# A change to a kernel

A Trainium2 kernel in raw Bass. Each change is traced through the code before it is run; then its result is given, and at the end why.

## The inputs

From the reference program:

~~~python
kernel_name = 'mk_flamingo_gated_d2_seqx_r8_786ae6'
~~~

The reference program's inputs, by name, type and shape:

~~~text
x: float32 [16, 56, 128]
ctx_1024: float32 [16, 1500, 128]
mask_BxS2_ff1: float32 [16, 1500]
mask_BxS2_if1: int32 [16, 1500]
g_xattn: float32 [2]
g_ffn: float32 [2]
L0_xattn_wq: float32 [128, 128]
L0_xattn_wk: float32 [128, 128]
L0_xattn_wv: float32 [128, 128]
L0_xattn_ln_gamma: float32 [128]
L0_xattn_ln_beta: float32 [128]
L0_xattn_dense_w: float32 [128, 128]
L0_xattn_dense_b: float32 [128]
L0_ffn_w_gate: float32 [512, 128]
L0_ffn_w_up: float32 [512, 128]
L0_ffn_w_down: float32 [128, 512]
L1_xattn_W_q: float32 [128, 128]
L1_xattn_b_q: float32 [128]
L1_xattn_W_k: float32 [128, 128]
L1_xattn_b_k: float32 [128]
L1_xattn_W_v: float32 [128, 128]
L1_xattn_b_v: float32 [128]
L1_xattn_W_o: float32 [128, 128]
L1_xattn_b_o: float32 [128]
L1_ffn_gate_w: float32 [8, 128]
L1_ffn_w1: float32 [512, 8, 128]
L1_ffn_b1: float32 [8, 512]
L1_ffn_w2: float32 [128, 8, 512]
L1_ffn_b2: float32 [8, 128]
~~~

## The kernel

This version passes the check below. Parts that the changes do not touch are left out, as marked.

~~~python
from contextlib import ExitStack
import concourse.bass as bass
from concourse import mybir
ALU = mybir.AluOpType
ACT = mybir.ActivationFunctionType
AX = mybir.AxisListType
F32 = mybir.dt.float32
BF16 = mybir.dt.bfloat16
I32 = mybir.dt.int32
B, S, D = 16, 56, 128
S2 = 1500
H, DK = 16, 8
T, TK = 12, 125
GT, NG = 4, 3
NT = B // 2
HALF = 64
ND = B * S // 128
COLS = NT * 128
INNER = 512
FC = INNER // 128
E = 8
# ... lines 22 to 26 left out
PAIRW = 2 * S
PW = 32
OTW = 64
# ... lines 30 to 32 left out
EPS_LN, EPS_IN = 1e-5, 1e-6
# ... lines 34 to 76 left out
    i, par = at
# ... lines 78 to 91 left out
    i, par = at
# ... lines 93 to 113 left out
    i, par = at
# ... lines 115 to 121 left out
def loads(b, par, n=1):
    return 8 * n * b + (16 - 8 * par) * n
# ... lines 124 to 135 left out
def build(nc, xh, ctxT, m0, m1, gates, rows, bq, bk, wkv0, wq0, dense0, wg0, wu0, wd0, wq1, wk1, wv1, wo1,
          gatew, w1, b1, w2, b2, bv, ident_in, hmask_in, hmask1_in, pmask_in,
          rank_in, out):
    with ExitStack() as ctx:
        def sb(name, shape, dt=F32):
            return ctx.enter_context(nc.sbuf_tensor(name, shape, dt))
        sems = {}
        def sem(name):
            if name not in sems:
                sems[name] = ctx.enter_context(nc.semaphore(name))
            return sems[name]
        x = sb("x", [128, NT, D])
        xn = sb("xn", [128, NT, D])
        t0 = sb("t0", [128, NT, D])
        att = sb("att", [128, NT, D])
        xT = sb("xT", [128, COLS])
        qT = sb("qT", [128, COLS])
        stats = sb("stats", [128, NT, 6])
        mv = sb("mv", [128, NT, 2])
        sd = sb("sd", [128, NT])
        rstd = sb("rstd", [128, NT])
        ident = sb("ident", [128, 128])
        identb = sb("identb", [128, 128], BF16)
        onesf = sb("onesf", [128, 128])
        hmask = sb("hmask", [128, H])
        hmask1 = sb("hmask1", [128, H])
# ... lines 162 to 165 left out
        eps_ln = sb("eps_ln", [128, 1])
        eps_in = sb("eps_in", [128, 1])
        gate_sb = sb("gate_sb", [128, 4])
        th = sb("th", [128, 4])
        row = sb("row", [128, 4, D])
        GAMMA, BETA, DENSE_B, B_O = range(4)
        gmask = sb("gmask", [128, D])
        bmask = sb("bmask", [128, D])
        wkv = sb("wkv", [128, 2, D])
        wkv_mean = sb("wkv_mean", [128, 2])
        wq0_sb = sb("wq0_sb", [128, D])
        dense_sb = sb("dense_sb", [128, D])
        bq_sb = sb("bq_sb", [128, 1])
        bk_sb = sb("bk_sb", [128, 1])
        wq1_sb = sb("wq1_sb", [128, D])
        wk1_sb = sb("wk1_sb", [128, D])
# ... lines 182 to 188 stand in the diff
        kscale = sb("kscale", [128, B * T])
        kbias = sb("kbias", [128, B * T])
        kept = sb("kept", [128, B])
        anykept = sb("anykept", [128, B])
        cT = [sb(f"cT{n}", [128, S2]) for n in range(2)]
        kvall = sb("kvall", [128, B, KVW])
        hbeta = sb("hbeta", [128, D])
        ks2 = sb("ks2", [128, 2])
        qk = xT
        ss = sb("ss", [128, 2, 2 * GT])
        sdk = sb("sdk", [128, 2, 2 * GT])
        rk = sb("rk", [128, 2, GT, 4])
        arena = sb("arena", [128, 8264])
        KN = arena[:, 0:3072].rearrange("p (s t d) -> p s t d", s=6, t=GT)
        VN = arena[:, 3072:6216].rearrange("p (s t d) -> p s t d", s=6, t=GT)
# ... lines 204 to 216 left out
        spare = sb("spare", [128, 1])
# ... lines 218 to 243 left out
        O = sb("O", [128, 2 * PAIRW])
        rden = sb("rden", [128, 4, 4])
        an = sb("an", [128, D])
        anT = sb("anT", [128, D])
        xe = sb("xe", [128, D])
        seen = sb("seen", [128, 1])
# ... lines 250 to 262 left out
        xd = t0[:, 0:ND, :]
        ps = ctx.enter_context(nc.psum_tensor("ps", [128, 8, 512], F32))
        ps2 = ps[:, :, :].rearrange("p b n -> p (b n)")
        def bank4(k):
            return ps2[:, 512 * k:512 * k + 1024].rearrange("p (t d) -> p t d", t=NT)
        def nd_place(t):
            return (2, KVW * t) if t < 2 else ((t - 2) // 3, KVW * ((t - 2) % 3))
        mixed = nc.dram_tensor("mixed", (B, H * S, DK), F32, kind="Internal").ap()
        x_flat = nc.dram_tensor("x_flat", (B * S, D), F32, kind="Internal").ap()
        pg_flat = nc.dram_tensor("pg_flat", (B * S, E), F32, kind="Internal").ap()
        block = ctx.enter_context(nc.Block())
        def bc(ap, n, shape):
            return ap.unsqueeze(n).broadcast_to(shape)
        def x_of(n):
# ... lines 277 to 288 stand in the diff
                if wait:
# ... lines 290 to 297 stand in the diff
            for dst, src in ((dense_sb[:], dense0), (wgu[:, 0, :], wg0), (wgu[:, 1, :], wu0), (wdn[:], wd0),
                             (mi[0:TK, :], m1), (hmask1[:], hmask1_in), (pmask[:], pmask_in),
                             (bv_sb[:], bv), (bq_sb[:], bq), (bk_sb[:], bk), (wq1_sb[:], wq1), (wk1_sb[:], wk1),
                             (wv1_sb[:], wv1), (wo1_sb[:], wo1), (rank[:], rank_in),
                             (gw_sb[:], gatew), (b2_sb[:], b2)):
                sp.dma_start(dst, src).then_inc(sem("late_in"), 16)
            for par in range(2):
                sp.wait_ge(sem("y_ready"), NG * (B - 1 + par))
                sp.dma_start(cT[par][:], ctxT[:, S2 * par:S2 * par + S2]).then_inc(sem(f"ctx1_in{par}"), 16)
            def mix_out(tiles, done):
                for i in tiles:
                    for par in range(2):
                        sp.dma_start(mixed[2 * i + par].rearrange("(h s) e -> s h e", h=H),
                                     att[HALF * par:HALF * par + S, i, :].rearrange("s (h e) -> s h e", h=H)
                                     ).then_inc(sem(done), 16)
            def mix_in(tiles, done):
                for par in range(2):
                    sp.dma_start(att[HALF * par:HALF * par + S, tiles, :],
                                 mixed.rearrange("(i two) (s j) e -> two s i (j e)", two=2, s=S)[par][:, tiles, :]
                                 ).then_inc(sem(done), 16)
# ... lines 318 to 325 left out
            def load_ctx1(at):
                w, par = 2 * at[0] + at[1], at[1]
                sp.wait_ge(sem("side_ready"), filled(prev(at), "V2"))
                sp.dma_start(cT[par][:], ctxT[:, bass.ds((w + 2) * S2, S2)]).then_inc(sem(f"ctx1_in{par}"), 16)
            def spread(rows, j):
                return rows[1 + j:128:STRIDE, :]
            def stack(b, par, first_pair):
                if first_pair:
                    sp.wait_ge(sem(f"ks{par}_ready"), 1 + par)
                else:
                    sp.wait_ge(sem("sc_ready"), T * (b - 1))
# ... lines 337 to 340 left out
                sp.wait_ge(sem("q_ready"), b + 1)
# ... lines 342 to 353 left out
            def experts(i):
                for par in range(2):
# ... lines 356 to 359 left out
                    sp.dma_start(w1_sb[par], w1[:, bass.ds(e * INNER, INNER)]).then_inc(sem(f"w1_in{par}"), 16)
                    sp.dma_start(b1_sb[par][:], b1[:, bass.ds(e * FC, FC)]).then_inc(sem(f"b1_in{par}"), 16)
                    if not first:
                        sp.wait_ge(sem("down_ready"), 2 * (e - 1))
                    sp.dma_start(w2_sb[par], w2[:, bass.ds(e * INNER, INNER)]).then_inc(sem(f"w2_in{par}"), 16)
            experts(0)
            for ready, count, src, flat, dst, name in (("e_var", NT, x, x_flat, xd, "xd"),
                                                       ("pg_ready", 1, pg, pg_flat, pgd[:], "pgd")):
                sp.wait_ge(sem(ready), count)
                for par in range(2):
                    sp.dma_start(flat.rearrange("(i two s) d -> two s i d", two=2, s=S)[par],
                                 src[HALF * par:HALF * par + S, :, :]).then_inc(sem(name + "_out"), 16)
                sp.wait_ge(sem(name + "_out"), 32)
                sp.dma_start(dst, flat.rearrange("(t p) d -> p t d", p=128)).then_inc(sem(name + "_in"), 16)
            with sp.Fori(1, E // 2) as i:
                experts(i)
            sp.wait_ge(sem("moe_done"), 2 * E)
            sp.dma_start(out.rearrange("b s d -> (b s) d").rearrange("(t p) d -> p t d", p=128),
                         xd).then_inc(sem("out_done"), 16)
            sp.wait_ge(sem("out_done"), 16)
# ... lines 380 to 413 stand in the diff
                    ins = nc.tensor.matmul(ps2[0:TK, 1024 * g + 256 * t:1024 * g + 256 * t + 256],
# ... lines 415 to 439 stand in the diff
                    bank, c = nd_place(t)
                    nc.tensor.matmul(ps[r:r + HALF, bank, c:c + KVW],
                                     qT[:, HALF * b:HALF * b + HALF], kvall[:, b, :], start=True, stop=True)
                    ins = nc.tensor.matmul(ps[r:r + HALF, bank, c:c + D],
                                           qk[:, HALF * b:HALF * b + HALF], hbeta[:], start=False, stop=True,
                                           skip_group_check=True)
                return ins
            def pair(i):
                first = isinstance(i, int) and i == 0
# ... lines 449 to 460 stand in the diff
            in_pairs(pe, pair, B // 2)
            def chain(at, unit, n, bank):
                def has_freed(earlier):
                    name, = names(n, earlier)
                    at0 = at if name in units(at) else prev(at)
                    if bank_of(at0, name) != bank:
# ... lines 467 to 469 left out
                psb = ps[:, bank, :].bitcast(BF16)
                if unit == "AT":
                    pe.wait_ge(sem("mix_in0" if n < 2 else "mix_in1"), 32)
                    return nc.tensor.transpose(ps[:, bank, 0:D], att[:, n, :], ident[:])
                if unit == "DE":
                    has_freed("AT")
                    return nc.tensor.matmul(ps[:, bank, 0:D], rowsT[:, z, :], dense_sb[:], start=True, stop=True)
                if unit == "XT":
                    pe.wait_ge(sem("xq_ready"), n + 1)
                    return nc.tensor.transpose(psb[:, 0:D], xqb[:, z, :], identb[:])
# ... lines 480 to 505 left out
            def fill(at, unit, b, par):
                bank = bank_of(at, unit)
# ... lines 508 to 510 left out
                if unit[0] == "K":
                    k = int(unit[1])
                    if k == 0:
                        if isinstance(b, int) and b == 0:
                            pe.wait_ge(sem("late_in"), LATE)
                        pe.wait_ge(sem(f"ctx1_in{par}"), loads(b, par))
# ... lines 517 to 544 left out
                elif unit == "OT":
                    pe.wait_ge(sem("o_ready"), b + 1)
                    wanted = ident[:].rearrange("p (q n) -> p q n", q=4)
                    for c in range(2):
                        for k in range(2):
                            lhs, at0 = O[:, PAIRW * c + S * k:PAIRW * c + S * k + S], OTW * (2 * c + k) + DK * (1 - k)
# ... lines 551 to 562 left out
            pe.wait_ge(sem("kv_read"), B)
# ... lines 564 to 588 left out
            def scores(at, t, k, first):
                b, par = 2 * at[0] + at[1], at[1]
                n = b * T + t
                if t == 0 and k == 0:
                    pe.wait_ge(sem(f"stacked{par}"), loads(b, par, 2 * STACK))
# ... lines 594 to 653 left out
            def up(e, par, first):
                pe.wait_ge(sem(f"w1_in{par}"), loads(e, par))
# ... lines 656 to 663 left out
            def down(e, par, first):
                pe.wait_ge(sem(f"w2_in{par}"), loads(e, par))
                pe.wait_ge(sem("h_ready"), 8 * e + 8)
                for k in range(2):
                    if not first:
                        pe.wait_ge(sem("moe_done"), 2 * e + k - 3)
                    for t in range(min(4, ND - 4 * k)):
                        for c in range(FC):
                            lhs = hT[:, par, c, 512 * k + 128 * t:512 * k + 128 * t + 128]
# ... lines 673 to 676 left out
            def second_biases():
                pe.wait_ge(sem("pgd_in"), 16)
                pe.wait_ge(sem("pg_ready"), 1)
                nc.tensor.transpose(ps[0:ND * E, 7, 0:128], pgd[:].rearrange("p t e -> p (t e)"),
                                    ident[:]).then_inc(sem("pgT_ps"), 1)
# ... lines 682 to 687 left out
            def pair2(i):
                fixed = isinstance(i, int)
                first, last = fixed and i == 0, fixed and i == E // 2 - 1
# ... lines 691 to 694 left out
                if not last:
                    up(2 * i + 2, 0, False)
                if first:
                    pe.wait_ge(sem("b2_done"), 1)
                down(2 * i + 1, 1, first)
# ... lines 700 to 720 stand in the diff
                if not (first_pair and k < 2):
                    act.wait_ge(sem("ss_ready"), n - 1)
                nc.scalar.activation(SQ[0:TK, k % 2, :], ps2[0:TK, 1024 * g:1024 * g + 1024], ACT.Square,
                                     scale=float(D) ** -0.5).then_inc(sem("sq_ready"), 1)
            def deviation(n, k):
                act.wait_ge(sem("ss_ready"), n + 1)
                nc.scalar.activation(sdk[0:TK, k % 2, :], ss[0:TK, k % 2, :], ACT.Sqrt,
                                     bias=eps_in[0:TK, :]).then_inc(sem("sdk_ready"), 1)
            def values(n, k):
                act.wait_ge(sem("kn_ready"), n + 1)
                act.wait_ge(sem("emc_ready"), n + 1)
                for t in range(GT):
                    c0 = 1024 * (k % NG) + 256 * t + D
                    ins = nc.scalar.activation(VN[0:TK, k, t, 0:D], ps2[0:TK, c0:c0 + D], ACT.Copy,
                                               scale=VN[0:TK, k, t, D + 2:D + 3])
                ins.then_inc(sem("vn_ready"), 1)
# ... lines 737 to 748 stand in the diff
                    for g in range(NG):
# ... lines 750 to 769 stand in the diff
                act.wait_ge(sem("side_ready"), filled(at, unit))
                if g == 0 and not (fixed(b) and b < 2):
                    act.wait_ge(sem("pv_done"), T * (b - 1))
                nc.scalar.copy(Vp[par][0:TK, GT * g:GT * g + GT, :, 1:1 + 2 * DK],
                               ps[0:TK, bank_of(at, unit), :].rearrange("p (t j d) -> p t j d", t=GT, j=NPAIR)
                               ).then_inc(sem("side_free"), 1)
            def key_part1(at, unit, b, par):
# ... lines 777 to 781 left out
                nc.scalar.activation(krest[:, cols], ps[:, bank_of(at, unit), 0:KCW],
                                     ACT.Identity, bias=bk_sb[:]).then_inc(sem("side_free"), 1)
                act.wait_ge(sem("side_free"), emptied(at, unit))
                nc.scalar.copy(KP[par][0][:, cols], krest[:, cols]).then_inc(sem("kp1_ready"), 1)
            def key_part2(b, par):
                act.wait_ge(sem("rest_ready"), KC * (b + 1))
                nc.scalar.copy(KP[par][1][:], krest).then_inc(sem("kp2_ready"), 1)
            def chain(at, unit, n):
                bank, free = bank_of(at, unit), sem(free_of(at, unit))
# ... lines 791 to 794 left out
                if unit in ("AT", "LT"):
                    nc.scalar.copy(rowsT[:, z, :], ps[:, bank, 0:D]).then_inc(free, 1)
                elif unit == "XT":
                    nc.scalar.copy(xqT[:, z, :], psb[:, 0:D]).then_inc(free, 1)
# ... lines 799 to 802 left out
                elif unit == "HT":
                    nc.scalar.copy(hqT[:, z, :, :].rearrange("p c n -> p (c n)"), psb[:, 0:INNER]).then_inc(free, 1)
                elif unit == "Q1":
                    if not (fixed(n) and n < 2):
                        act.wait_ge(sem("q_ready"), 2 * n)
                    nc.scalar.activation(QP[0][:, z, :], ps[:, bank, 0:D], ACT.Identity,
                                         bias=bq_sb[:]).then_inc(sem("qp0_ready"), 1)
# ... lines 810 to 831 left out
            def exponentials(b, par, t, first):
# ... lines 833 to 837 left out
                src = ps[0:TK, 2 * (t % 2):2 * (t % 2) + 2, 0:HQ2]
                nc.scalar.activation(P[t % 2][0:TK, :].rearrange("p (k n) -> p k n", k=2), src, ACT.Exp,
                                     scale=kscale[0:TK, bass.ds(n, 1)],
                                     bias=kbias[0:TK, bass.ds(n, 1)]).then_inc(sem("p_ready"), 1)
            def take_sums(at, b):
                act.wait_ge(sem("pv_done"), T * (b + 1))
                if "OT" in units(prev(at)):
                    act.wait_ge(sem("side_ready"), filled(prev(at), "OT"))
                nc.scalar.copy(O[:], ps[:, 7, 0:2 * PAIRW]).then_inc(sem("o_ready"), 1)
            def mixed_rows(at):
                act.wait_ge(sem("side_ready"), filled(at, "FT"))
                nc.scalar.copy(anT[:], ps[:, 6, 0:D]).then_inc(sem("side_free"), 1)
            def normed_rows(at, n):
                act.wait_ge(sem("side_ready"), filled(at, "ET"))
                nc.scalar.copy(seen[:], eps_ln[:])
                nc.scalar.copy(xT[:, bass.ds(n * D, D)], ps[:, 6, 0:D]).then_inc(sem("side_free"), 1)
# ... lines 854 to 885 left out
            def inner(e, par, first_pair):
                act.wait_ge(sem(f"b1_in{par}"), loads(e, par))
                for u in range(8):
# ... lines 889 to 892 left out
                    nc.scalar.activation(hT[:, par, c, 8 * S * k:8 * S * k + 8 * S], ps[:, u % 4, 0:8 * S],
                                         ACT.Gelu_apprx_tanh,
                                         bias=b1_sb[par][:, c:c + 1]).then_inc(sem("h_ready"), 1)
# ... lines 896 to 900 left out
        def _(pool):
# ... lines 902 to 911 left out
            def keys(b, par, g, first):
# ... lines 913 to 915 left out
                nc.gpsimd.tensor_tensor(VN[0:TK, k, :, D:D + 3], emcat[0:TK, bass.ds(b * T + GT * g, GT), :],
                                        rk[0:TK, k % 2, :, 1:4], ALU.mult).then_inc(sem("emc_ready"), 1)
                pool.wait_ge(sem("kn_ready"), n + 1)
# ... lines 919 to 922 left out
                nc.gpsimd.tensor_tensor(kn, kn, bc(row[0:TK, BETA, :], 1, [TK, GT, D]),
                                        ALU.add).then_inc(sem("kb0_ready"), 1)
# ... lines 925 to 929 left out
            def key_part3(b, par):
                pool.wait_ge(sem("kp2_ready"), b + 1)
                nc.gpsimd.tensor_tensor(KP[par][2][:], krest, KP[par][1][:], ALU.subtract).then_inc(sem("kp3_ready"), 1)
            def parts(n):
# ... lines 934 to 937 left out
                nc.gpsimd.tensor_tensor(QP[2][:, z, :], qrest[:, z, :], QP[1][:, z, :],
                                        ALU.subtract).then_inc(sem("qp_ready"), 1)
            def masked(par, n):
                z = slot(n)
                nc.gpsimd.tensor_tensor(Qb[par][:], bc(QP[0][:, z, HALF * par:HALF * par + S], 1, [128, H, S]),
                                        bc(hmask1[:], 2, [128, H, S]), ALU.mult).then_inc(sem("qb_ready"), 1)
            def queries(b, par, n, at):
                if at is not None:
                    pool.wait_ge(sem("aux_ready"), filled(at, MXS[-1]))
                    pool.wait_ge(sem(f"stacked{par}"), loads(b - 2, par, 2 * STACK))
# ... lines 948 to 955 left out
                ins.then_inc(sem("q_ready"), 1)
            def deviation(n, j):
                z = slot(n)
                pool.wait_ge(sem("c_var"), turn(n, j, 3))
                nc.gpsimd.tensor_tensor(sd[:, z:z + 1], mv[:, z, 1:2], (eps_ln if j else eps_in)[:], ALU.add).then_inc(sem("eps_added"), 1)
                pool.wait_ge(sem("eps_added"), turn(n, j, 3))
                nc.gpsimd.tensor_tensor(rstd[:, z:z + 1], sd[:, z:z + 1], mhalf[:], ALU.pow).then_inc(sem("rstd_ready"), 1)
            def biased(n):
                nc.gpsimd.tensor_tensor(x_of(n), x_of(n), bmask[:], ALU.add).then_inc(sem("bo_added"), 1)
            def last_deviation(n):
                pool.wait_ge(sem("e_var"), n + 1)
                nc.gpsimd.tensor_tensor(sd[:, 2:3], mv[:, 2, 1:2], eps_ln[:], ALU.add).then_inc(sem("e_added"), 1)
                pool.wait_ge(sem("e_added"), n + 1)
                nc.gpsimd.tensor_tensor(rstd[:, 2:3], sd[:, 2:3], mhalf[:], ALU.pow).then_inc(sem("e_rstd"), 1)
# ... lines 970 to 1012 left out
        def _(dve):
            v = nc.vector
            steps = [0]
            def step(ins):
# ... lines 1017 to 1072 stand in the diff
                                AX.X, ALU.add).then_inc(sem("ss_ready"), 1)
            def keys(b, n, k, first_pair):
                g = k % NG
                dve.wait_ge(sem("sdk_ready"), n + 1)
                if not (first_pair and k < 2):
                    dve.wait_ge(sem("emc_ready"), n - 1)
                r = rk[0:TK, k % 2, :, :]
                v.reciprocal(r[:, :, 0:4:3], sdk[0:TK, k % 2, :].rearrange("p (t j) -> p t j", j=2)
# ... lines 1081 to 1083 left out
                y = ps2[0:TK, 1024 * g:1024 * g + 1024].rearrange("p (t n) -> p t n", t=GT)[:, :, 0:D]
                v.tensor_tensor(KN[0:TK, k, :, :], y, bc(r[:, :, 0], 2, [TK, GT, D]),
                                ALU.mult).then_inc(sem("kn_ready"), 1)
            def relu(n, k):
                dve.wait_ge(sem("kb0_ready"), n + 1)
                kn = KN[0:TK, k, :, :]
                v.tensor_scalar(kn, kn, 0.0, EPS_IN, ALU.max, ALU.add).then_inc(sem("kp_ready"), 1)
            def state(b, par):
                dve.wait_ge(sem("kv_done"), NG * (b + 1) + SLOTS)
                dve.wait_ge(sem("ks2_ready"), b + 1)
                kv = ps[:, 6 + par, :]
                v.tensor_tensor(kvall[:, bass.ds(b, 1), 0:D], kv[:, 0:D].unsqueeze(1), gmask[:].unsqueeze(1), ALU.mult)
                v.tensor_tensor(kvall[:, bass.ds(b, 1), D:KVW], hmask[:].unsqueeze(1),
                                bc(kv[:, D + 1:D + 2], 1, [128, 1, H]), ALU.mult).then_inc(sem("kv_read"), 1)
            def pair(i):
                first = isinstance(i, int) and i == 0
                for par in range(2):
                    b = 2 * i + par
# ... lines 1102 to 1112 stand in the diff
            state(B - 2, 0)
            relu(last, SLOTS - 1)
            def nd(t):
                bank, c = nd_place(t)
                return ps[:, bank, c:c + KVW]
            def normalise(tiles):
                for t in tiles:
                    ins = v.tensor_scalar(xn[:, t, 0:H], nd(t)[:, D:KVW], EPS_IN, None, ALU.add)
                step(ins)
                lo, hi = tiles[0], tiles[-1] + 1
                step(v.reciprocal(xn[:, lo:hi, H:2 * H], xn[:, lo:hi, 0:H]))
                for t in tiles:
                    ins = v.tensor_tensor(att[:, t, :].rearrange("p (h d) -> p h d", h=H),
                                          nd(t)[:, 0:D].rearrange("p (h d) -> p h d", h=H),
                                          bc(xn[:, t, H:2 * H], 2, [128, H, DK]), ALU.mult)
# ... lines 1128 to 1131 left out
            def add_beta(lo, hi):
                step(v.tensor_tensor(x[:, lo:hi, :], x[:, lo:hi, :], bc(bmask[:], 1, [128, hi - lo, D]), ALU.add))
# ... lines 1134 to 1160 left out
            def masks():
                v.tensor_scalar(kscale[0:TK, :], keep[0:TK, :], SCALE, None, ALU.mult)
                step(v.tensor_scalar(keep[0:TK, :], keep[0:TK, :], 1.0, None, ALU.subtract))
                v.tensor_tensor(kbias[0:TK, :].rearrange("p (b t) -> p b t", b=B),
                                keep[0:TK, :].rearrange("p (b t) -> p b t", b=B),
                                bc(anykept[0:TK, :], 2, [TK, B, T]), ALU.mult).then_inc(sem("kb_ready"), 1)
# ... lines 1167 to 1175 left out
            def statistics(n, j, src):
                z = slot(n)
                v.bn_stats(stats[:, z, :], src).then_inc(sem("c_stat"), 1)
                dve.wait_ge(sem("c_stat"), turn(n, j, 3))
                pause()
                v.bn_aggr(mv[:, z, :], stats[:, z, :]).then_inc(sem("c_var"), 1)
            def key_rest(b, par, k):
                dve.wait_ge(sem("kp1_ready"), KC * b + (k + 1))
                cols = slice(KCW * k, KCW * k + KCW)
                v.tensor_tensor(krest[:, cols], krest[:, cols], KP[par][0][:, cols],
                                ALU.subtract).then_inc(sem("rest_ready"), 1)
# ... lines 1187 to 1192 left out
            def dense(at, n):
                z = slot(n)
                name, = names(n, "DE")
                src, free = opened(at, name)
                v.tensor_tensor(lin[:, z, :], src, row[:, DENSE_B, :], ALU.add).then_inc(free, 1)
                closed(at, name)
                statistics(n, 0, lin[:, z, :])
            def first_sum(n):
# ... lines 1201 to 1206 left out
                v.scalar_tensor_tensor(x_of(n), lin[:, z, :], rstd[:, z:z + 1], x_of(n), ALU.mult,
                                       ALU.add).then_inc(sem("x1_ready"), 1)
# ... lines 1209 to 1211 left out
            def row_steps(n, j, src):
# ... lines 1213 to 1219 left out
                v.reciprocal(qs[:, z:z + 1], cu[:, z:z + 1]).then_inc(sem("qs_ready"), 1)
# ... lines 1221 to 1238 left out
            def gate(at, n):
                z = slot(n)
                name, = names(n, "G")
                src, free = opened(at, name)
                dve.wait_ge(sem("tanh_ready"), n + 1)
                v.scalar_tensor_tensor(silu[:, z, :], silu[:, z, :], 1.0, src, ALU.add, ALU.mult).then_inc(free, 1)
            def hidden(at, n):
                z = slot(n)
                name, before_it = names(n, "U", "G")
                src, free = opened(at, name)
# ... lines 1249 to 1265 left out
            def second_sum(at, n):
                z = slot(n)
                name, = names(n, "DN")
                src, free = opened(at, name)
# ... lines 1270 to 1279 left out
            def query_parts(at, n):
                z = slot(n)
                name, = names(n, "Q1")
                src, free = opened(at, name)
# ... lines 1284 to 1315 left out
            def empty(at, unit, b, par):
                bank = bank_of(at, unit)
# ... lines 1318 to 1331 left out
            def heads(at, b, par):
                bank, r = bank_of(at, "OT"), slice(HALF * par, HALF * par + S)
# ... lines 1334 to 1340 left out
                dst = an[r, :].rearrange("p (c q k d) -> p k c q d", c=2, q=4, k=2)
                rd = rden[r, :, :].rearrange("p (c k) q -> p k c q", c=2)
                for k in range(2):
                    lo = (DK + 1) * (1 - k)
                    src = four[:, k::2, lo:lo + 4 * (DK + 1)].rearrange("p c (q n) -> p c q n", q=4)[:, :, :, 0:DK]
# ... lines 1346 to 1547 left out
~~~

## The check

Each version is built for the chip and then run in the instruction-level simulator with its race detector on. The run must end, and the outputs must be finite and agree with the reference within bounds. A version can fail by a data race, a semaphore race, a deadlock, NaN or inf, wrong values, a read of memory that it has not written, or a refusal by the build. The simulator fills memory that was never written with NaN and refuses most reads of bytes that still belong to an earlier tile.

## Change 1, to the kernel above

~~~diff
--- before.py
+++ after.py
@@ -182,7 +182,6 @@
         wv1_sb = sb("wv1_sb", [128, D])
         wo1_sb = sb("wo1_sb", [128, D])
         em = sb("em", [128, B * T])
-        em2 = sb("em2", [128, B * T])
         emcat = sb("emcat", [128, B * T, 3])
         mi = sb("mi", [128, B * T], I32)
         keep = sb("keep", [128, B * T])
@@ -277,12 +276,14 @@
             return x[:].rearrange("p t d -> p (t d)")[:, bass.ds(n * D, D)]
         @block.sync
         def _(sp):
+            sp.dma_start(wkv[:], wkv0).then_inc(sem("wkv_in"), 16)
+            sp.dma_start(cT[0][:, 0:GT * TK], ctxT[:, 0:GT * TK]).then_inc(sem("ctx0_first"), 16)
             sp.dma_start(x[:], xh).then_inc(sem("x_in"), 16)
             sp.dma_start(ident[:], ident_in).then_inc(sem("x_in"), 16)
-            sp.dma_start(wkv[:], wkv0).then_inc(sem("wkv_in"), 16)
+            sp.dma_start(em[0:TK, :], m0).then_inc(sem("em_in"), 16)
+            sp.dma_start(cT[0][:, GT * TK:S2], ctxT[:, GT * TK:S2]).then_inc(sem("ctx0_in0"), 16)
             sp.dma_start(row[:], rows).then_inc(sem("setup_in"), 16)
             sp.dma_start(wq0_sb[:], wq0).then_inc(sem("setup_in"), 16)
-            sp.dma_start(em[0:TK, :], m0).then_inc(sem("setup_in"), 16)
             sp.dma_start(hmask[:], hmask_in).then_inc(sem("setup_in"), 16)
             sp.dma_start(gate_sb[:], gates).then_inc(sem("setup_in"), 16)
             def load_ctx0(b, par, wait):
@@ -290,8 +291,10 @@
                     sp.wait_ge(sem("y_ready"), NG * (b - 1))
                 sp.dma_start(cT[par][:], ctxT[:, bass.ds(b * S2, S2)]).then_inc(sem(f"ctx0_in{par}"), 16)
             def pair0(i):
+                first = isinstance(i, int) and i == 0
                 for par in range(2):
-                    load_ctx0(2 * i + par, par, not (isinstance(i, int) and i == 0))
+                    if not (first and par == 0):
+                        load_ctx0(2 * i + par, par, not first)
             pair0(0)
             with sp.Fori(1, B // 2) as i:
                 pair0(i)
@@ -380,34 +383,35 @@
         LATE = 17 * 16
         @block.tensor
         def _(pe):
-            def transpose_tiles(src, bank, done):
-                for t in range(NT):
-                    ins = nc.tensor.transpose(bank4(bank)[:, t, :], src[:, t, :], ident[:])
-                    if t % 4 == 3:
-                        ins.then_inc(sem(done), 1)
-            def project_tiles(lhs, ready, w, bank, done):
-                for t in range(NT):
-                    if t % 4 == 0:
-                        pe.wait_ge(sem(ready), t // 4 + 1)
-                    ins = nc.tensor.matmul(bank4(bank)[:, t, :], lhs[:, 128 * t:128 * t + 128], w,
-                                           start=True, stop=True)
-                ins.then_inc(sem(done), 1)
-            pe.wait_ge(sem("x_in"), 32)
-            pe.wait_ge(sem("ln_done"), 1)
-            transpose_tiles(xn, 0, "xT0_ps")
-            pe.wait_ge(sem("setup_in"), 80)
-            project_tiles(xT, "xT0_ready", wq0_sb[:], 2, "q0_ps")
+            def turned_rows(half, bank):
+                pe.wait_ge(sem("x_in"), 32)
+                pe.wait_ge(sem("ln_done"), half + 1)
+                for t in range(4):
+                    ins = nc.tensor.transpose(ps[:, bank, D * t:D * t + D], xn[:, 4 * half + t, :], ident[:])
+                ins.then_inc(sem("xT0_ps"), 1)
+            def query_rows(half, bank):
+                pe.wait_ge(sem("setup_in"), 64)
+                pe.wait_ge(sem("xT0_ready"), half + 1)
+                if half:
+                    pe.wait_ge(sem("q0_in"), half)
+                for t in range(4 * half, 4 * half + 4):
+                    ins = nc.tensor.matmul(ps[:, bank, D * (t % 4):D * (t % 4) + D], xT[:, D * t:D * t + D],
+                                           wq0_sb[:], start=True, stop=True)
+                ins.then_inc(sem("q0_ps"), 1)
+            def turned_query(i, bank):
+                pe.wait_ge(sem("q_ready"), i + 1)
+                if bank == 6:
+                    pe.wait_ge(sem("kv_read"), 2 * i + 1)
+                nc.tensor.transpose(ps[:, bank, 0:D], xe[:], ident[:]).then_inc(sem("qT_ps"), 1)
             def y_group(b, par, g, first):
                 n = NG * b + g
-                if g == 0:
-                    pe.wait_ge(sem(f"ctx0_in{par}"), loads(b, par))
                 if first:
+                    pe.wait_ge(sem("wkv_ready" if g == 0 else "ctx0_in0"), 1 if g == 0 else 16)
                     if g == 0:
-                        pe.wait_ge(sem("wkv_ready"), 1)
-                    if g == 2:
-                        pe.wait_ge(sem("q0T_ready"), 2)
+                        pe.wait_ge(sem("ctx0_first"), 16)
                 else:
-                    pe.wait_ge(sem("kn_ready"), n - 2)
+                    if g == 0:
+                        pe.wait_ge(sem(f"ctx0_in{par}"), loads(b, par))
                     pe.wait_ge(sem("vn_ready"), n - 2)
                 for t in range(GT):
                     c0 = (GT * g + t) * TK
@@ -415,25 +419,28 @@
                                            cT[par][:, c0:c0 + TK], wkv[:].rearrange("p k d -> p (k d)"),
                                            start=True, stop=True)
                 ins.then_inc(sem("y_ready"), 1)
-            def kv_group(b, par, g, first):
+            def kv_group(b, par, g, first, last):
                 n = NG * b + g
-                if g == 0 and not first:
+                if g == 0 and first:
+                    pe.wait_ge(sem("q0_in" if par else "xT0_ready"), 2)
+                elif g == 0:
                     pe.wait_ge(sem("kv_read"), b - 1)
-                    pe.wait_ge(sem("ks2_ready"), b - 1)
+                    if par == 0:
+                        pe.wait_ge(sem("qT_ready"), b // 2)
                 pe.wait_ge(sem("kp_ready"), n + 1)
-                pe.wait_ge(sem("vn_ready"), n + 1)
-                pe.wait_ge(sem("emc_ready"), n + 1)
+                if last:
+                    pe.wait_ge(sem("vn_ready"), n + 1)
                 s6 = NG * par + g
                 for t in range(GT):
                     ins = nc.tensor.matmul(ps[:, 6 + par, 0:D + 2], KN[0:TK, s6, t, :], VN[0:TK, s6, t, 0:D + 2],
                                            start=(g == 0 and t == 0), stop=(g == NG - 1 and t == GT - 1))
                 ins.then_inc(sem("kv_done"), 1)
             pe.sem_inc(sem("kv_done"), SLOTS)
-            y_group(0, 0, 0, True)
-            pe.wait_ge(sem("q0_ready"), 1)
-            transpose_tiles(t0, 4, "q0T_ps")
-            for g in range(1, NG):
+            for g in range(NG):
                 y_group(0, 0, g, True)
+            turned_rows(0, 7)
+            turned_rows(1, 6)
+            query_rows(0, 7)
             def numerators(batches):
                 for b in batches:
                     t, r = b // 2, HALF * (b % 2)
@@ -449,12 +456,17 @@
                 last = isinstance(i, int) and i == B // 2 - 1
                 for g in range(NG):
                     y_group(2 * i + 1, 1, g, False)
-                    kv_group(2 * i, 0, g, first)
+                    kv_group(2 * i, 0, g, first, last)
+                    if first and g == 0:
+                        query_rows(1, 7)
                 for g in range(NG):
                     if not last:
                         y_group(2 * i + 2, 0, g, False)
-                    kv_group(2 * i + 1, 1, g, first)
+                        if g == 2:
+                            turned_query(i, 6)
+                    kv_group(2 * i + 1, 1, g, first, last)
                     if last and g == 1:
+                        turned_query(i, 3)
                         pe.wait_ge(sem("qk_ready"), 8)
                         numerators(range(0, 4)).then_inc(sem("nd_ready"), 1)
                         numerators(range(4, 8))
@@ -700,21 +712,27 @@
             in_pairs(pe, pair2, E // 2)
         @block.scalar
         def _(act):
-            def ln_std(n, eps):
-                act.wait_ge(sem("ln_var"), n)
-                nc.scalar.activation(sd[:], mv[:, :, 1], ACT.Sqrt, bias=eps[:]).then_inc(sem("ln_std"), 1)
-            def copy_halves(dst, bank, done, ready):
-                for k in range(2):
-                    act.wait_ge(sem(done), k + 1)
-                    nc.scalar.copy(dst[:, 512 * k:512 * k + 512], ps[:, bank + k, :]).then_inc(sem(ready), 1)
             def fill_ones(n, lo, hi):
                 nc.scalar.copy(KSF[n][:, lo:hi], two_ones[:].broadcast_to([128, hi - lo])).then_inc(sem(f"ks{n}_ready"), 1)
             act.wait_ge(sem("setup_done"), 1)
+            nc.scalar.activation(seen[:], eps_in[:], ACT.Sqrt, bias=eps_in[:])
             fill_ones(0, 0, KSW // 2 + 1)
-            ln_std(1, eps_ln)
-            copy_halves(xT, 0, "xT0_ps", "xT0_ready")
-            ln_std(2, eps_in)
-            copy_halves(qT, 4, "q0T_ps", "q0T_ready")
+            def row_deviations():
+                act.wait_ge(sem("ln_var"), 1)
+                nc.scalar.activation(sd[:], mv[:, :, 1], ACT.Sqrt, bias=eps_ln[:]).then_inc(sem("ln_std"), 1)
+            def turned_rows(half, bank):
+                act.wait_ge(sem("xT0_ps"), half + 1)
+                nc.scalar.copy(xT[:, 512 * half:512 * half + 512], ps[:, bank, :]).then_inc(sem("xT0_ready"), 1)
+            def query_rows(half, bank):
+                act.wait_ge(sem("q0_ps"), half + 1)
+                nc.scalar.copy(t0[:, 4 * half:4 * half + 4, :].rearrange("p t d -> p (t d)"),
+                               ps[:, bank, :]).then_inc(sem("q0_in"), 1)
+            def query_deviation(i):
+                act.wait_ge(sem("q_var"), i + 1)
+                nc.scalar.activation(sd[:, 0:1], mv[:, 0, 1:2], ACT.Sqrt, bias=eps_in[:]).then_inc(sem("q_std"), 1)
+            def turned_query(i, bank):
+                act.wait_ge(sem("qT_ps"), i + 1)
+                nc.scalar.copy(qT[:, bass.ds(D * i, D)], ps[:, bank, 0:D]).then_inc(sem("qT_ready"), 1)
             def square(b, par, g, first_pair):
                 n, k = NG * b + g, NG * par + g
                 act.wait_ge(sem("y_ready"), n + 1)
@@ -737,12 +755,12 @@
             def key_sums(b, par):
                 act.wait_ge(sem("kv_done"), NG * (b + 1) + SLOTS)
                 nc.scalar.copy(ks2[:, par:par + 1], ps[:, 6 + par, D:D + 1]).then_inc(sem("ks2_ready"), 1)
-            def beta_queries(b, par):
+            def beta_queries(b, par, tile):
                 act.wait_ge(sem("ks2_ready"), b + 1)
+                act.wait_ge(sem("qT_ready"), tile + 1)
                 cols = bass.ds(HALF * b, HALF)
                 nc.scalar.activation(qk[:, cols], qT[:, cols], ACT.Copy,
                                      scale=ks2[:, par:par + 1]).then_inc(sem("qk_ready"), 1)
-            act.wait_ge(sem("q0T_ready"), 2)
             def pair(i):
                 first = isinstance(i, int) and i == 0
                 for par in range(2):
@@ -750,20 +768,31 @@
                         k = NG * par + g
                         n = NG * (2 * i + par) + g
                         square(2 * i + par, par, g, first)
+                        if first and k == 0:
+                            row_deviations()
+                        if first and k in (3, 4):
+                            query_rows(k - 3, 7)
+                        if k == 2 and not first:
+                            turned_query(i - 1, 6)
                         if g == 0 and not first:
                             key_sums(2 * i + par - 2, par)
-                        if g == 1 and not first:
-                            beta_queries(2 * i + par - 2, par)
+                        if k >= 4 and not first:
+                            beta_queries(2 * i + k - 6, k - 4, i - 1)
                         if not (first and k < 1):
                             values(n - 1, (k - 1) % SLOTS)
+                        if first and k in (1, 2):
+                            turned_rows(k - 1, 8 - k)
                         deviation(n, k)
+                        if k == 3:
+                            query_deviation(i)
             in_pairs(act, pair, B // 2)
             key_sums(B - 2, 0)
             values(NG * B - 1, SLOTS - 1)
-            beta_queries(B - 2, 0)
+            turned_query(NT - 1, 3)
+            beta_queries(B - 2, 0, NT - 1)
             key_sums(B - 1, 1)
-            beta_queries(B - 1, 1)
-            act.wait_ge(sem("setup_in"), 80)
+            beta_queries(B - 1, 1, NT - 1)
+            act.wait_ge(sem("setup_in"), 64)
             nc.scalar.activation(th[:], gate_sb[:], ACT.Tanh).then_inc(sem("th_ready"), 1)
             def values1(at, unit, b, par):
                 g = int(unit[1])
@@ -1017,56 +1046,68 @@
                 steps[0] += 1
                 ins.then_inc(sem("dve_step"), 1)
                 dve.wait_ge(sem("dve_step"), steps[0])
-            def layernorm(n, src, dst, signal=None):
-                for t in range(NT):
-                    ins = v.bn_stats(stats[:, t, :], src[:, t, :])
-                step(ins)
-                for t in range(NT):
-                    ins = v.bn_aggr(mv[:, t, :], stats[:, t, :])
-                ins.then_inc(sem("ln_var"), 1)
-                dve.wait_ge(sem("ln_std"), n)
-                step(v.reciprocal(rstd[:], sd[:]))
-                for t in range(NT):
-                    ins = v.tensor_scalar(dst[:, t, :], src[:, t, :], mv[:, t, 0:1], rstd[:, t:t + 1],
-                                          ALU.subtract, ALU.mult)
-                if signal:
-                    ins.then_inc(sem(signal), 1)
-                else:
-                    step(ins)
-            def rows_of(k):
-                return bc(row[:, k, :], 1, [128, NT, D])
             v.memset(onesf[:], 1.0)
             v.memset(eps_ln[:], EPS_LN)
             v.memset(eps_in[:], EPS_IN)
             v.memset(mhalf[:], -0.5)
             v.memset(two_ones[:], TWO_ONES)
-            v.memset(an[:], 0.0)
-            v.memset(att[:], 0.0).then_inc(sem("setup_done"), 1)
-            dve.wait_ge(sem("x_in"), 32)
-            layernorm(1, x, xn, "ln_done")
-            step(v.tensor_copy(identb[:], ident[:]))
+            v.memset(an[:], 0.0).then_inc(sem("setup_done"), 1)
+            v.memset(att[:], 0.0)
+            v.memset(rk[:], 1.0)
             dve.wait_ge(sem("wkv_in"), 16)
             step(v.tensor_reduce(wkv_mean[:], wkv[:], AX.X, ALU.add, negate=True))
             step(v.tensor_scalar(wkv_mean[:], wkv_mean[:], 1.0 / D, None, ALU.mult))
             for k in range(2):
                 ins = v.tensor_scalar(wkv[:, k, :], wkv[:, k, :], wkv_mean[:, k:k + 1], None, ALU.add)
             ins.then_inc(sem("wkv_ready"), 1)
-            dve.wait_ge(sem("setup_in"), 80)
-            step(v.tensor_tensor(em2[0:TK, :], em[0:TK, :], em[0:TK, :], ALU.mult))
-            v.tensor_copy(emcat[0:TK, :, 0], em2[0:TK, :])
-            v.tensor_copy(emcat[0:TK, :, 2], em2[0:TK, :])
-            v.memset(rk[:], 1.0)
+            dve.wait_ge(sem("x_in"), 32)
+            for t in range(NT):
+                ins = v.bn_stats(stats[:, t, :], x[:, t, :])
+            step(ins)
+            for t in range(NT):
+                ins = v.bn_aggr(mv[:, t, :], stats[:, t, :])
+            ins.then_inc(sem("ln_var"), 1)
+            dve.wait_ge(sem("em_in"), 16)
+            two = bc(em[0:TK, :], 2, [TK, B * T, 2])
+            v.tensor_tensor(emcat[0:TK, :, 0:3:2], two, two, ALU.mult)
             v.tensor_copy(emcat[0:TK, :, 1], em[0:TK, :]).then_inc(sem("em_ready"), 1)
-            hm3 = bc(hmask[:], 2, [128, H, DK])
-            v.tensor_tensor(gmask[:].rearrange("p (h d) -> p h d", h=H),
-                            row[:, GAMMA, :].rearrange("p (h d) -> p h d", h=H), hm3, ALU.mult)
-            step(v.tensor_tensor(hbeta[:].rearrange("p (h d) -> p h d", h=H),
-                                 row[:, BETA, :].rearrange("p (h d) -> p h d", h=H), hm3, ALU.mult))
-            dve.wait_ge(sem("q0_ps"), 1)
-            layernorm(2, bank4(2), t0)
-            step(v.tensor_tensor(t0[:], t0[:], rows_of(GAMMA), ALU.mult))
-            step(v.tensor_tensor(t0[:], t0[:], rows_of(BETA), ALU.add))
-            v.tensor_scalar(t0[:], t0[:], 0.0, EPS_IN, ALU.max, ALU.add).then_inc(sem("q0_ready"), 1)
+            dve.wait_ge(sem("setup_in"), 64)
+            def normed_rows(half):
+                for t in range(4 * half, 4 * half + 4):
+                    ins = v.tensor_scalar(xn[:, t, :], x[:, t, :], mv[:, t, 0:1], rstd[:, t:t + 1],
+                                          ALU.subtract, ALU.mult)
+                ins.then_inc(sem("ln_done"), 1)
+            def head_masks():
+                step(v.tensor_copy(identb[:], ident[:]))
+                hm3 = bc(hmask[:], 2, [128, H, DK])
+                v.tensor_tensor(gmask[:].rearrange("p (h d) -> p h d", h=H),
+                                row[:, GAMMA, :].rearrange("p (h d) -> p h d", h=H), hm3, ALU.mult)
+                step(v.tensor_tensor(hbeta[:].rearrange("p (h d) -> p h d", h=H),
+                                     row[:, BETA, :].rearrange("p (h d) -> p h d", h=H), hm3, ALU.mult))
+            def query_of(i):
+                return t0[:].rearrange("p t d -> p (t d)")[:, bass.ds(i * D, D)]
+            def query_statistics(i, first):
+                dve.wait_ge(sem("q0_in"), 1 if first else 2)
+                v.bn_stats(stats[:, 0, :], query_of(i)).then_inc(sem("q_stat"), 1)
+            def query_variance(i):
+                dve.wait_ge(sem("q_stat"), i + 1)
+                v.memset(spare[:], 0.0)
+                v.bn_aggr(mv[:, 0, :], stats[:, 0, :]).then_inc(sem("q_var"), 1)
+            def centred_query(i):
+                dve.wait_ge(sem("q_std"), i + 1)
+                v.reciprocal(rstd[:, 0:1], sd[:, 0:1]).then_inc(sem("q_rstd"), 1)
+                v.scalar_tensor_tensor(query_of(i), query_of(i), mv[:, 0, 0:1], row[:, GAMMA, :], ALU.subtract,
+                                       ALU.mult).then_inc(sem("q_gamma"), 1)
+            def scaled_query(i):
+                dve.wait_ge(sem("q_rstd"), i + 1)
+                dve.wait_ge(sem("q_gamma"), i + 1)
+                v.scalar_tensor_tensor(query_of(i), query_of(i), rstd[:, 0:1], row[:, BETA, :], ALU.mult,
+                                       ALU.add).then_inc(sem("q_beta"), 1)
+            def clipped_query(i, first):
+                if not first:
+                    dve.wait_ge(sem("qT_ps"), i)
+                dve.wait_ge(sem("q_beta"), i + 1)
+                v.tensor_scalar(xe[:], query_of(i), 0.0, EPS_IN, ALU.max, ALU.add).then_inc(sem("q_ready"), 1)
             def norms(n, k):
                 dve.wait_ge(sem("sq_ready"), n + 1)
                 v.tensor_reduce(ss[0:TK, k % 2, :], SQ[0:TK, k % 2, :].rearrange("p (j d) -> p j d", d=D),
@@ -1102,11 +1143,29 @@
                     for g in range(NG):
                         n, k = NG * b + g, NG * par + g
                         norms(n, k)
+                        if first and k == 1:
+                            normed_rows(1)
                         if not (first and k < 2):
                             relu(n - 2, (k - 2) % SLOTS)
                         if g == 0 and not first:
                             state(b - 2, par)
+                        if k == 2:
+                            query_statistics(i, first)
+                        if k == 5:
+                            scaled_query(i)
                         keys(b, n, k, first)
+                        if first and k == 0:
+                            dve.wait_ge(sem("ln_std"), 1)
+                            step(v.reciprocal(rstd[:], sd[:]))
+                            normed_rows(0)
+                        if first and k == 3:
+                            head_masks()
+                        if k == 2:
+                            query_variance(i)
+                        if k == 4:
+                            centred_query(i)
+                        if k == 5:
+                            clipped_query(i, first)
             in_pairs(dve, pair, B // 2)
             last = NG * B - 1
             relu(last - 1, SLOTS - 2)
~~~

### Trace

1. Hunks in order.
- `em2` is removed.
- SP: `wkv` and a first slice of `cT[0]` move ahead of `x`. New semaphores are `ctx0_first` and `em_in`. `setup_in` now totals 64. The rest of `cT[0]` goes on `ctx0_in0`, and `pair0(0)` skips par 0.
- PE: new `turned_rows`, `query_rows` and `turned_query` use banks 7, 6 and 3. `y_group` drops `kn_ready`. `kv_group` drops `ks2_ready`, `emc_ready` and most `vn_ready` waits.
- ACT: per-half and per-pair copies with `xT0_ready`, `q0_in`, `q_std`, `qT_ready`. A Sqrt into `seen` is added.
- DVE: set-up is reordered, `setup_done` moves to the `an` memset, and query steps spread over the pairs use `q_stat`, `q_var`, `q_rstd`, `q_gamma`, `q_beta`, `q_ready`, with `xe` as buffer.

2. Load counts. `loads(0,0)`=16, `loads(2,0)`=32, `loads(1,1)`=16. `ctx0_in0` gets 16 from the remainder of batch 0, then 16 from batch 2, so the wait of 32 stands for batch 2. Group 0 reads columns 0..499, which is `GT * TK`=500, and waits `ctx0_first`; groups 1 and 2 wait `ctx0_in0` 16. `setup_in` has row, wq0, hmask and gates, 4·16=64, and the printed waits say 64. Pool lines 902 to 911 are left out.

3. Does `em_ready`, now before the DVE's `setup_in` wait, let Pool read `row` early? Pool's BETA add follows `pool.wait_ge(sem("kn_ready"), n + 1)`, and `kn_ready` comes from DVE after `dve.wait_ge(sem("setup_in"), 64)`. Ordered. `emcat[0:TK, :, 0:3:2]` is [125,192,2], matching `two`; all SBUF on DVE, legal.

4. Dropped `kn_ready` in `y_group`: `values` waits `kn_ready` n+1 before `vn_ready`, so `vn_ready` carries it. Dropped `vn_ready` in `kv_group`: batch 0, g=0 needs 1, and y_group(1,1,0) with n=3 waited 1. Middle: batch 2i+1 needs 6i+4+g, and y_group(2i+2,0,g) waited 6i+8+g−2−2 = 6i+4+g. In the last pair the explicit wait remains. `emc_ready` is carried by `values`. Equal counts, so no early read of VN.

5. First trip, banks 6 and 7. PE: three y groups in banks 0..5, transposes into 7 and 6, then `query_rows(0,7)` after `xT0_ready` 1, so ACT has read bank 7. kv_group(0,0,0) on bank 6 waits `xT0_ready` 2. `query_rows(1,7)` waits `q0_in` 1, and kv_group(1,1,0) on bank 7 waits `q0_in` 2. No bank is reused before its reader finishes.

6. Does the first trip hang? DVE k=2 waits `q0_in` 1 in `query_statistics` after norms(2) and relu(0). ACT reaches `query_rows(0,7)` at k=3 after deviation(2), which needs `ss_ready` 3 (norms(2), already issued), and square(3), which needs y_ready 4. PE's y_group(1,1,0) needs `vn_ready` 1 and the load on `ctx0_in1`. `query_deviation(0)` at ACT k=3 needs `q_var` 1, issued by DVE at the end of k=2. `centred_query` at k=4 needs `q_std` 1. The chain advances.

7. Middle trip: PE `turned_query(i,6)` waits `kv_read` 2i+1, which is state(2i) at DVE pair i+1, k=0. That needs square(6i+6), hence y_ready 6i+7, and relu(6i+4); PE has already issued y group 6i+8. No cycle. State waited `ks2_ready`, so ACT's read of bank 6 is also over. kv_group(2i+2,0,0) then waits `qT_ready` i+1.

8. Last trip: `turned_query(7,3)` writes bank 3, last used by y group 46. kv_group(15,1,1,last) waited `vn_ready` 47, so `values(46)` and its predecessors are done. `nd_place` gives banks 0, 1 and 2 only. PE's later `kv_read` B follows state(15), hence key_sums(15,1), which ACT issues after its bank 3 copy. Clear.

9. Scratch reuse on DVE: `stats[:, 0]`, `mv[:, 0]`, `sd[:, 0:1]`, `rstd[:, 0:1]`. Each same-engine read after write has a wait: `q_stat`, `q_rstd`, `q_gamma`, `q_beta`, and `q_std` for the mean, through ACT's `q_var`. The Trainium skill on VectorE says the DRAIN alone does not make such a read safe; these semaphores do. `xe` is rewritten only after `qT_ps` i. `xT` as `qk` is written from pair 1, after `q0_ps` 2 was seen by ACT.

10. Are the new semaphore names free? `sem(name)` returns the one already in `sems`, so equal names are one counter. `clipped_query` ends with `.then_inc(sem("q_ready"), 1)`. Pool's `queries` ends with `ins.then_inc(sem("q_ready"), 1)`. The SP's `stack` has `sp.wait_ge(sem("q_ready"), b + 1)`, and ACT's Q1 has `act.wait_ge(sem("q_ready"), 2 * n)`. All share a counter.

11. Values: DVE adds one per pair, 8 in all, before the second part of the kernel. Before the change the counter stood at 0 there on the printed lines, and Pool's b-th query set made it b+1. Now it starts at 8. `stack(0,0,True)` waits for 1 and passes on DVE's increments; `stack` up to batch 7 passes with no query set of Pool done, and batch 8 waits 9, which Pool reaches with batch 0. Every wait is eight batches early. No printed line clears the counter or adds 8 to the waits.

12. What does the early wait expose? The DMAs at lines 342 to 353 follow that wait and are left out, but it is the wait on Pool's query result, so they take what `queries` writes. The other wait printed in `stack` for the first pair is `ks{par}_ready`, incremented by ACT's `fill_ones`; later it is `sc_ready`, T·(b−1), about older batches. Neither follows Pool's set for b. Lines 337 to 340 are left out. On ACT, n=2 waits 4, already met, so this wait no longer keeps the rewrite of `QP[0][:, z, :]` behind Pool's reads for an earlier tile: a second unordered pair, unless left-out lines order it in another way.

13. Which class? DVE's 8 increments precede Pool's first in the flow, since Pool's queries come from the second part, and PE's waits in the first part see DVE's increments only. So the counter order is probably definite; the damage is memory accesses with nothing between them. Unwritten bytes or wrong values could be the symptom, but the race detector sees the pair on any schedule.

14. Weighing: banks, counts and first-trip waits close. The reused `q_ready` does not. The forecast is an unordered access between Pool's query writes and the stacking DMAs, with the ACT rewrite of `QP[0]` behind it. A semaphore-race report is the next likely form.

Verdict before the run: it fails with a data race (chance of passing: 6 in 100).

### Result

The version read memory that it had not written, or went out of bounds.

~~~text
RuntimeError: Attempt to read data for sbuf tensor QD0_0 (id: 86) accessed memory that's uninitialized
~~~

## Trying a fix

Steps 10 to 12 found it. `clipped_query` adds 8 to `q_ready` before Pool's `queries`, so `stack`'s wait for `b + 1` passes unfilled. The unwritten `QD0_0` is likely a query buffer read there. The repair gives DVE and `turned_query` their own counter, leaving Pool's counts intact.

~~~diff
--- before.py
+++ after.py
@@ -400,5 +400,5 @@
                 ins.then_inc(sem("q0_ps"), 1)
             def turned_query(i, bank):
-                pe.wait_ge(sem("q_ready"), i + 1)
+                pe.wait_ge(sem("q0_ready"), i + 1)
                 if bank == 6:
                     pe.wait_ge(sem("kv_read"), 2 * i + 1)
@@ -1108,5 +1108,5 @@
                     dve.wait_ge(sem("qT_ps"), i)
                 dve.wait_ge(sem("q_beta"), i + 1)
-                v.tensor_scalar(xe[:], query_of(i), 0.0, EPS_IN, ALU.max, ALU.add).then_inc(sem("q_ready"), 1)
+                v.tensor_scalar(xe[:], query_of(i), 0.0, EPS_IN, ALU.max, ALU.add).then_inc(sem("q0_ready"), 1)
             def norms(n, k):
                 dve.wait_ge(sem("sq_ready"), n + 1)
~~~

`q0_ready` lost its old increment and wait in this change, so it now counts only the eight clipped queries, and `turned_query` waits for i + 1 of them. `q_ready` again holds only Pool's increments, which restores the waits in `stack` and Q1. The remaining risk is a fault in the second part that the early read hid, such as another new name shared with a left-out line, or a dropped ordering wait. The first part's banks and counts appear closed. Chance of passing: 85 in 100.

The patched version passed the check.

The run confirms that separating the two counters removes the fault; the patched version was not run on a chip. The rename cures the fault: each wait again counts its own producer, no wait is added, and nothing of the change is given up. The run had both hunks together, so neither is proven alone. That `QD0_0` is the buffer which `stack` reads is a guess at left-out lines, marked as likely in the try.

## Why change 1 failed

The deciding rule is in the code: `sem(name)` returns the existing entry of `sems`, so a wait for a count stands for its own producer only if no other increment of that name can fill the producer's place in the count. Before the change, the printed increment of `q_ready` was Pool's alone, counted from 0, and that protected the stacking DMAs and ACT's Q1 rewrite.

The result on a chip could also be wrong (not run): the DMA could carry stale SBUF bytes, since the architecture page of the Trainium skill says engines synchronize only through semaphores.

The trace in hindsight. Steps 10 and 11 reached the cause and their counts hold. Step 13 went wrong in choosing the class: "the race detector sees the pair on any schedule". It assumed that a race report would come before a memory fault. For batch 0 no earlier query set exists, so step 11's "with no query set of Pool done" already meant unwritten bytes, and the check lists such a read as its own failure. Step 13 named unwritten bytes only in passing, and step 14 did not rank them at all.

Step 4 writes the wait as "6i+8+g−2−2"; the group index is 6i+6+g, so the wait is 6i+6+g−2. Both give 6i+4+g, so its conclusion stands.

The second unordered pair that step 12 forecast, the early rewrite of `QP[0]` through `act.wait_ge(sem("q_ready"), 2 * n)`, was never reported, and left-out lines might order it in another way. In the patched version that wait holds again, because the same rename removes the 8 surplus increments.

To carry over. When a change adds an increment under a semaphore name looked up by string, search the whole kernel for that name and recount every wait on it. If an early wait guards a buffer's first fill, weigh a read of unwritten memory as well as a race report.
